# A change to a kernel

A Trainium2 kernel in raw Bass. Each change is traced through the code before it is run; then its result is given, and at the end why.

## The kernel

This version passes the check below. Parts that the changes do not touch are left out, as marked.

~~~python
from contextlib import ExitStack
import itertools
import numpy as np
import concourse.bass as bass
from concourse import mybir
F32 = mybir.dt.float32
BF16 = mybir.dt.bfloat16
F32R = mybir.dt.float32r
ALU = mybir.AluOpType
ACT = mybir.ActivationFunctionType
AX = mybir.AxisListType
B = 32
T_IMG, T_TXT = 64, 32
T = T_IMG + T_TXT
D = 192
HALF = D // 2
PATCH, CIN = 16, 3
KP = CIN * PATCH * PATCH
KC = KP // 128
NH, DH = 12, 16
HH = NH // 2
HPAD = 32
# ... lines 23 to 27 left out
NS = 64
F = 768
FC = F // 128
GS = 8
NGR = NS // GS
SC = 4
# ... lines 34 to 47 stand in the diff
NPAIR = 2 * B
assert NTILES >= (2 * NTOK + NE * 127) // 128 and UNIT == SC * FC * D
EPS = 1e-5
UNROLL = 4
N_CLOCK = 384
def item(eng, sem, b, per=1):
    eng.wait_ge(sem, b * per + per)
def reused(eng, sem, b, depth, per=1):
    if not isinstance(b, int) or b >= depth:
        eng.wait_ge(sem, b * per - (depth - 1) * per)
def steps(eng, n, stages, unroll=UNROLL, depth=UNROLL):
    last = max(lag for _, lag in stages)
    first = -(-(last + depth) // unroll) * unroll
    for t in range(first):
        for stage, lag in stages:
            if t >= lag:
                stage(t - lag, (t - lag) % unroll)
    end = n // unroll
    with eng.Fori(first // unroll, end) as j:
        for u in range(unroll):
            for stage, lag in stages:
                stage(j * unroll + (u - lag), (u - lag) % unroll)
    for t in range(end * unroll, n + last):
        for stage, lag in stages:
            if t - lag < n:
                stage(t - lag, (t - lag) % unroll)
def few_steps(n, stages, unroll=2):
    for t in range(n + max(lag for _, lag in stages)):
        for stage, lag in stages:
            if 0 <= t - lag < n:
                stage(t - lag, (t - lag) % unroll)
# ... lines 79 to 90 left out
def build(nc, A):
    with ExitStack() as ctx:
        g = Prog(nc)
        def sem(name):
            return ctx.enter_context(nc.semaphore(name))
        def sb(name, shape, dt=F32):
# ... lines 97 to 110 stand in the diff
        g.ring = [g.flat[:, u * UNIT:(u + 1) * UNIT] for u in range(NF)]
        g.raw = g.flat[:, (NF - 2) * UNIT:NF * UNIT]
        g.h = g.flat[0:T, NF * UNIT:].rearrange("p (b d) -> p b d", d=D)
        g.s_e, g.s_hi, g.s_lo, g.s_top, g.s_b1r = (sem(n) for n in ("s_e", "s_hi", "s_lo", "s_top", "s_b1r"))
        g.s_x = [sem(f"s_x{i}") for i in range(NX)]
        g.s_add = sem("s_add")
        g.s_ring = [sem(f"s_ring{i}") for i in range(NU)]
        psum = ctx.enter_context(nc.psum_tensor("psum", [128, 8, 512], F32))
        g.ps = psum
# ... lines 120 to 150 left out
def layernorm_scale(eng_v, eng_s, g, s):
    st = g.stats
    mean, half_diff, var, sq = (g.lnt[:, i, :] for i in range(4))
    if eng_v is not None:
        v = eng_v
        v.tensor_tensor(mean, st[:, :, 1], st[:, :, 4], ALU.add).then_inc(s, 1)
        v.tensor_tensor(half_diff, st[:, :, 1], st[:, :, 4], ALU.subtract).then_inc(s, 1)
# ... lines 158 to 164 left out
        v.reciprocal(g.rstd[:, :], sq).then_inc(s, 1)
        v.wait_ge(s, 8)
        v.scalar_tensor_tensor(g.nmr[:, :], mean, -0.5, g.rstd[:, :], ALU.mult, ALU.mult).then_inc(s, 1)
# ... lines 168 to 192 left out
    for gr in range(NGR):
# ... lines 194 to 197 left out
ORDER = use_order()
TURN = {unit: u for u, unit in enumerate(ORDER)}
def load_unit(sp, A, g, u):
    gr, part = ORDER[u]
    src = A["slot_w1"][2 * gr + part] if part < 2 else A["slot_w2"][2 * gr + part - 2]
    sp.dma_start(g.ring[u % NU], src).then_inc(g.s_ring[u % NU], 16)
# ... lines 204 to 215 left out
def embed(nc, A, g):
    NT = B * T_IMG
    CH = 512
    NCH = NT // CH
# ... lines 220 to 222 left out
    with ExitStack() as ctx:
        def sem(name):
            return g.phase_sem(name)
        def sb(name, shape, dt=F32):
            return ctx.enter_context(nc.sbuf_tensor(name, shape, dt))
# ... lines 228 to 233 left out
        ones = sb("ones_e", [128, 128])
# ... lines 235 to 237 left out
        s_ones, s_wsign, s_wabs, s_sfps, s_sf = (sem(n) for n in ("e_ones", "e_wsign", "e_wabs", "e_sfps", "e_sf"))
# ... lines 239 to 296 left out
        def _(v):
# ... lines 298 to 301 left out
            def scale_tiles(c):
                for u in range(TPC):
                    v.wait_ge(s_tile, c * TPC + u + 1)
                    for i in range(2):
                        b = c * (2 * TPC) + 2 * u + i
                        v.tensor_tensor(g.h[0:T_IMG, bass.ds(b, 1), :],
                                        g.ps[64 * i:64 * i + 64, u, 0:D].unsqueeze(1),
                                        sf[64 * i:64 * i + 64, :].unsqueeze(1), ALU.mult).then_inc(s_out, 1)
            v.wait_ge(s_txt, 16)
            with v.Fori(0, NCH) as c:
                scale_tiles(c)
                v.wait_ge(s_out, c * SPC + (SPC + 2 * TPC))
                for i in range(SPC):
                    v.bn_stats(g.stats[:, bass.ds(c * SPC + i, 1), :].rearrange("p a s -> p (a s)"),
                               g.h[:, bass.ds(c * SPC + i, 1), :].rearrange("p a d -> p (a d)")).then_inc(s_stats, 1)
            v.wait_ge(s_stats, B)
            layernorm_scale(v, None, g, s_ln)
def attention0(nc, A, g):
    with ExitStack() as ctx:
        def sem(name):
            return g.phase_sem("a_" + name)
        def sb(name, shape, dt=F32):
            return ctx.enter_context(nc.sbuf_tensor("a_" + name, shape, dt))
# ... lines 325 to 354 left out
        scores = g.ps[0:T, 3:6, 0:HG * T].rearrange("p r (h t) -> p r h t", t=T)
        bank_pT = [g.ps[0:T, 6 + r % 2, 0:HG * T] for r in range(NG)]
# ... lines 357 to 363 stand in the diff
            pool.memset(vv[:, :, :, :], 1.0).then_inc(s_vset, 1)
            pool.wait_ge(s_vset, 1)
            pool.memset(xT[HALF:HALF + 1, :, 1, :], 1.0).then_inc(s_set, 1)
            pool.wait_ge(s_w, 7 * 16)
            def norm_input(b, i):
                reused(pool, s_xTp, b, 2)
                pool.tensor_scalar(xn[:, i % 2, :].unsqueeze(1), g.h[:, bass.ds(b, 1), :], g.rstd[:, bass.ds(b, 1)],
                                   g.nmr[:, bass.ds(b, 1)], ALU.mult, ALU.add).then_inc(s_xn, 1)
            def add_bias(b, i):
                item(pool, s_xn, b)
                hb = g.h[:, bass.ds(b, 1), :]
                pool.tensor_tensor(hb, hb, bo[:, :].unsqueeze(1), ALU.add).then_inc(s_bo, 1)
            few_steps(B, [(norm_input, 0), (add_bias, 0)], UNROLL)
        @block.scalar
        def _(act):
# ... lines 379 to 384 left out
            def x_copy(b, i):
                item(act, s_xTp, b)
                reused(act, s_vp, b, 2)
                act.activation(xT[0:HALF, i % 2, :, :],
                               bank_x[0:HALF, 0:2 * T].rearrange("p (k t) -> p k t", k=2), ACT.Copy).then_inc(s_xTs, 1)
            def q_copy(b, i):
                item(act, s_qp, b)
                reused(act, s_sc, b, 2)
                act.activation(qT[:, i % 2, :, :], bank_q[:, :, :], ACT.Copy).then_inc(s_qs, 1)
# ... lines 394 to 399 left out
            def v_copy(b, i):
                item(act, s_vp, b)
                reused(act, s_oTp, b, 4)
                act.activation(vv[:, i, :, 0:DH],
                               bank_x[0:T, 2 * T:2 * T + D].rearrange("p (h d) -> p h d", d=DH), ACT.Copy).then_inc(s_vs, 1)
            def exponent(b, i):
                item(act, s_sub, b)
                act.activation(p[:, i % 2, :, :], p[:, i % 2, :, :], ACT.Exp, scale=DH ** -0.5).then_inc(s_exp, 1)
            def p_copy(b, r):
                act.wait_ge(s_pTp, b * NG + r + 1)
                reused(act, s_oTp, b, 1)
                act.activation(pT[:, r, :, :], bank_pT[r].rearrange("p (h t) -> p h t", t=T), ACT.Copy).then_inc(s_pTs, 1)
# ... lines 412 to 420 left out
        def _(v):
            def residual(b, i):
                item(v, s_op, b)
                item(v, s_bo, b)
                hb = g.h[:, bass.ds(b, 1), :]
                v.tensor_tensor(hb, bank_out.unsqueeze(1), hb, ALU.add).then_inc(s_res, 1)
# ... lines 427 to 432 left out
            def subtract(b, i):
# ... lines 434 to 465 left out
        def _(pe):
# ... lines 467 to 502 left out
            def score(b, i):
                item(pe, s_ks, b)
                reused(pe, s_sub, b, 1)
                for hf in range(2):
                    for r in range(NG):
                        rows = slice(HPAD * r, HPAD * r + HPAD)
# ... lines 509 to 537 left out
                for c in range(2):
                    mm = pe.matmul(bank_out, oT[:, c, :], wo[:, c, :], start=(c == 0), stop=(c == 1))
                mm.then_inc(s_op, 1)
# ... lines 541 to 547 stand in the diff
            return ctx.enter_context(nc.sbuf_tensor("m_" + name, shape, dt))
        g.yT = sb("yT", [128, KQ, SH, B])
        g.combT = sb("combT", [128, B, T])
        dispatch(nc, A, g)
# ... lines 552 to 561 stand in the diff
    NQ = B // CH
    with ExitStack() as ctx:
        def sem(name):
            return g.phase_sem("d_" + name)
        def sb(name, shape, dt=F32):
            return ctx.enter_context(nc.sbuf_tensor("d_" + name, shape, dt))
# ... lines 568 to 594 left out
        def wide(small, n):
            return small.unsqueeze(2).broadcast_to([small.shape[0], small.shape[1], n])
# ... lines 597 to 599 left out
        def _(v):
            v.tensor_scalar(neg_mean[:, :], g.lnt[:, 0, :], -0.5, None, ALU.mult).then_inc(s_neg, 1)
            v.tensor_tensor(t_ms[:, :], g.rstd[:, :], g.rstd[:, :], ALU.mult).then_inc(s_chain, 1)
# ... lines 603 to 615 left out
            v.wait_ge(s_bn, NP)
# ... lines 617 to 619 left out
            v.wait_ge(s_bn, NP + 3)
            v.tensor_tensor(m_a, m_a, m_b, ALU.add).then_inc(s_bn, 1)
            v.wait_ge(s_bn, NP + 4)
# ... lines 623 to 684 left out
        def _(act):
# ... lines 686 to 691 left out
            def square(q, i):
                act.wait_ge(s_u, q * 2 + 1)
                act.activation(junk[:, :].unsqueeze(1), u[:, bass.ds(q * 2, 1), :], ACT.Square,
                               accum_out=ss[:, bass.ds(q * 2, 1)]).then_inc(s_sq, 1)
                act.wait_ge(s_sq, q + 1)
            steps(act, NP, [(x_copy, 1), (square, 0)])
            act.wait_ge(s_bn, NP + 5)
# ... lines 699 to 705 left out
            def turned_copy(q, i):
                item(act, s_cTp, q)
                act.activation(g.combT[:, chunk(q), :], b_cT, ACT.Copy).then_inc(s_cTs, 1)
            def y_copy(q, i):
                item(act, s_yp, q)
                act.activation(g.yT[:, :, :, chunk(q)].rearrange("p k s b -> p b k s"), b_y,
                               ACT.Copy).then_inc(s_ys, 1)
            few_steps(NQ, [(dispatch_exp, 1), (combine_exp, 1), (turned_copy, 2), (y_copy, 3)])
        @block.tensor
        def _(pe):
# ... lines 716 to 723 left out
            def products(q, i):
# ... lines 725 to 749 left out
            def gather(q, i):
                item(pe, s_dTs, q)
                reused(pe, s_ys, q, 1)
                for b in range(CH):
                    for k in range(KQ):
                        for r in range(2):
                            mm = pe.matmul(b_y[64 * r:64 * r + 64, b, k, :], u[:, q * CH + b, 64 * k:64 * k + 64],
# ... lines 757 to 763 stand in the diff
        def sem(name):
            return g.phase_sem("f_" + name)
        def sb(name, shape, dt=F32):
            return ctx.enter_context(nc.sbuf_tensor("f_" + name, shape, dt))
# ... lines 768 to 772 left out
        y2g = sb("y2g", [128, 2, 2, D])
        b2 = sb("b2", [2 * NS, D])
        s_b2w = sem("b2w")
        s_b1, s_b2, s_h1, s_hid_a, s_hid_v, s_hTp, s_hb, s_gelu, s_y2p, s_y2s = (
            sem(n) for n in ("b1", "b2", "h1", "hid_a", "hid_v", "hTp", "hb", "gelu", "y2p", "y2s"))
        s_y2 = sem("y2")
        s_put = [sem(f"put_{i}") for i in range(2)]
# ... lines 780 to 798 stand in the diff
                if part < 2:
                    sp.wait_ge(s_h1, 2 * gr + 2)
                else:
                    sp.wait_ge(s_y2p, 2 * gr + part - 1)
# ... lines 803 to 819 stand in the diff
        def _(act):
            def evacuate(gr):
                for n in range(2):
                    act.wait_ge(s_h1, 2 * gr + n + 1)
                    if gr >= 1:
                        act.wait_ge(s_hTp, 3 * gr)
                    act.activation(hid[:, 0, n * N2:(n + 1) * N2], b_h[n][0], ACT.Copy).then_inc(s_hid_a, 1)
# ... lines 827 to 832 left out
            for gr in range(NGR):
                gelu(gr)
# ... lines 835 to 841 stand in the diff
                for n in range(2):
                    v.wait_ge(s_h1, 2 * gr + n + 1)
                    if gr >= 1:
                        v.wait_ge(s_hTp, 3 * gr)
                    v.tensor_copy(hid[:, 1, n * N2:(n + 1) * N2], b_h[n][1]).then_inc(s_hid_v, 1)
            def add_bias(gr):
# ... lines 848 to 855 left out
            def y_copy(gr):
                v.wait_ge(s_y2p, 2 * gr + 2)
                if gr >= 2:
                    v.wait_ge(s_put[gr % 2], 16 * (gr // 2))
                v.tensor_copy(y2g[:, gr % 2, :, :], g.ps[:, 7, 0:2 * D].rearrange("p (r d) -> p r d", r=2)).then_inc(s_y2s, 1)
# ... lines 861 to 868 left out
        def _(pe):
            def landed(gr, part):
                u = TURN[gr, part]
                pe.wait_ge(g.s_ring[u % NU], 16 * (u // NU + 1))
                return g.ring[u % NU]
            def first(gr):
# ... lines 875 to 878 left out
                for n in range(2):
                    for k in range(KQ):
# ... lines 881 to 887 stand in the diff
            def turn(gr):
                pe.wait_ge(s_hid_a, 2 * gr + 2)
# ... lines 890 to 914 left out
def combine(nc, A, g):
    NB = 8
    with ExitStack() as ctx:
        def sem(name):
            return g.phase_sem("c_" + name)
        s_mm, s_res, s_st, s_ln = (sem(n) for n in ("mm", "res", "st", "ln"))
        block = ctx.enter_context(nc.Block())
        @block.tensor
        def _(pe):
            for b in range(B):
                if b >= NB:
                    pe.wait_ge(s_res, b - NB + 1)
                pe.matmul(g.ps[0:T, b % NB, 0:D], g.combT[:, b, :], g.y2[:, b, :], start=True, stop=True).then_inc(s_mm, 1)
# ... lines 928 to 941 left out
def attention1(nc, A, g):
    with ExitStack() as ctx:
        def sem(name):
            return g.phase_sem("b_" + name)
        def sb(name, shape, dt=F32):
            return ctx.enter_context(nc.sbuf_tensor("b_" + name, shape, dt))
# ... lines 948 to 964 left out
        ones = sb("ones", [HALF, T])
        s_keep, s_hTp, s_hTs, s_gp, s_gs, s_ones, s_cs = (
# ... lines 967 to 1059 left out
        def _(act):
            def norm_input(b, i):
                reused(act, s_xTp, b, 2)
                act.activation(xn[:, i % 2, :], g.h[:, b, :], ACT.Identity, scale=g.rstd[:, b:b + 1],
                               bias=g.nmr[:, b:b + 1]).then_inc(s_xn, 1)
# ... lines 1065 to 1108 left out
        def _(pe):
# ... lines 1110 to 1121 left out
            def transpose_p(b, i):
                item(pe, s_exp, b)
                reused(pe, s_pTs, b, 1)
                pe.transpose(b_pT, p[:, i % 2, :], g.ident[0:T, 0:T]).then_inc(s_pTp, 1)
# ... lines 1126 to 1133 left out
            def project_v(b, i):
# ... lines 1135 to 1137 left out
                mm.then_inc(s_v, 1)
# ... lines 1139 to 1156 left out
            def gate(b, i):
                item(pe, s_hTs, b)
                if isinstance(b, int) and b == 0:
                    pe.wait_ge(s_w, 5 * 16)
                for k in range(2):
                    mm = pe.matmul(b_g, hT[:, i % 2, k, :], wr[:, k, :], start=(k == 0), stop=(k == 1))
                mm.then_inc(s_gp, 1)
            steps(pe, B, [(gate, 7), (transpose_x, 1), (project, 2), (transpose_qk, 3), (transpose_p, 4), (turn_h, 6),
                          (project_v, 2), (score, 3), (attend, 4)])
            pe.wait_ge(s_ones, 1)
            pe.wait_ge(s_gs, B)
            for k in range(2):
                mm = pe.matmul(b_cs, ones[:, :], wr[:, k, :], start=(k == 0), stop=(k == 1))
            mm.then_inc(s_cs, 1)
def route(nc, A, g):
    with ExitStack() as ctx:
        def sem(name):
            return g.phase_sem("r1_" + name)
# ... lines 1175 to 1201 stand in the diff
        b1_lo = sb("b1_lo", [128, NE * F // 128], F32R)
        s_b1, s_b1h, s_b1l = sem("b1"), sem("b1h"), sem("b1l")
        many = sb("many", [T, 128, PART], BF16)
# ... lines 1205 to 1220 stand in the diff
        def _(sp):
            sp.dma_start(A["out"][0:NTOK, :].rearrange("(b t) d -> t b d", t=T), g.h[:, :, :]).then_inc(s_h, 16)
            sp.dma_start(b1s[:, :], A["moe_b1"].rearrange("e (q f) -> (e q) f", f=NE * F // 128)).then_inc(s_b1, 16)
            sp.wait_ge(s_zero, 1)
            sp.dma_start(A["out"][NTOK:NTOK + 128, :], zero[:, 0:D]).then_inc(s_tab, 16)
            sp.dma_start(A["xtab"][NTOK:NTOK + 128, :], zero[:, :]).then_inc(s_tab, 16)
            rows = A["xtab"][0:NTOK, :].rearrange("(b t) d -> t b d", t=T)
            for q in range(4):
# ... lines 1229 to 1236 stand in the diff
            pool.memset(ones[:, :], 1.0).then_inc(s_ones, 1)
            pool.memset(zero[:, :], 0.0).then_inc(s_zero, 1)
            pool.wait_ge(s_b1h, 1)
            pool.tensor_tensor(b1_lo[:, :], b1s[:, :], b1_hi[:, :].bitcast(F32), ALU.subtract).then_inc(s_b1l, 1)
# ... lines 1241 to 1246 left out
        def _(act):
            act.wait_ge(g.s_rw, 64)
            act.activation(many[:, :, :], iota[0:T, :].unsqueeze(2).broadcast_to([T, 128, PART]), ACT.Copy).then_inc(s_many, 1)
            act.activation(number[:, :], iota[0:T, 0:B], ACT.Copy).then_inc(s_many, 1)
            act.wait_ge(s_d, 1)
            act.activation(ex[:, :], ex[:, :], ACT.Exp).then_inc(s_ex, 1)
# ... lines 1253 to 1264 stand in the diff
        def _(v):
            done = [0]
            def link(ins):
                done[0] += 1
                ins.then_inc(s_v, 1)
                v.wait_ge(s_v, done[0])
            def wide(x, n):
                return x.unsqueeze(2).broadcast_to([x.shape[0], x.shape[1], n])
            v.wait_ge(g.s_rw, 64)
            v.wait_ge(s_ones, 1)
            link(v.tensor_tensor(g.lg[:, :, :], g.lg[:, :, :], wide(g.rstd[:, :], NE), ALU.mult))
            link(v.tensor_tensor(key[:, :, :], wide(g.nmr[:, :], NE),
                                 g.colsum[:, :].unsqueeze(1).broadcast_to([T, B, NE]), ALU.mult))
            link(v.tensor_tensor(g.lg[:, :, :], g.lg[:, :, :], key[:, :, :], ALU.add))
            experts = iota[0:T, 0:NE].unsqueeze(1).broadcast_to([T, B, NE])
            for k in range(2):
                src = g.lg if k == 0 else lg2
# ... lines 1282 to 1290 stand in the diff
            v.wait_ge(s_ex, 1)
# ... lines 1292 to 1302 stand in the diff
                                      cnt[:, :, :].rearrange("p e b -> p (e b)"), 0.0, ALU.mult, ALU.add))
            upto_, n_, tiles, ctiles, shift = (e8[:, i, :] for i in range(5))
            start = e8[:, 5, :]
            link(v.tensor_copy(upto_, cum[:, :, B - 1]))
            link(v.memset(start, 0.0))
            link(v.tensor_copy(e8[:, 5, 1:NE], e8[:, 0, 0:NE - 1]))
            link(v.tensor_tensor(n_, upto_, start, ALU.subtract))
            link(v.tensor_scalar(tiles, n_, 1.0 / 128, 127.0 / 128 - 0.5 + 1.0 / 256, ALU.mult, ALU.add))
            link(v.tensor_scalar(tiles, tiles, MAGIC, None, ALU.add))
            link(v.tensor_scalar(tiles, tiles, -MAGIC, None, ALU.add))
# ... lines 1313 to 1323 stand in the diff
            link(v.tensor_scalar(tile[:, :, :], tile[:, :, :], -MAGIC, None, ALU.add))
            link(v.scalar_tensor_tensor(row[:, :, :], tile[:, :, :], -128.0, place[:, :, :], ALU.mult, ALU.add))
            link(v.tensor_copy(tile_b[:, :, :], tile[:, :, :]))
            v.wait_ge(s_many, 2)
            def along(x, n):
                return x.unsqueeze(1).broadcast_to([T, n, PART])
            for q in range(NP):
                i, k = q % 2, q * PART // B
                cols = slice(PART * q % B, PART * q % B + PART)
                if q >= 2:
                    v.wait_ge(s_part, q - 1)
                v.tensor_tensor(occ[:, i, :, :], many[:, 0:NTILES, :], along(tile_b[:, k, cols], NTILES),
                                ALU.is_equal).then_inc(s_occ, 1)
                v.tensor_tensor(ohp[:, i, :, :], many[:, :, :], along(row[:, k, cols], 128), ALU.is_equal).then_inc(s_ohp, 1)
# ... lines 1338 to 1365 stand in the diff
                    mm = pe.matmul(b_list, ohp[:, q % 2, :, j], info[:, q % 2, :, :, j], start=(q == 0 and j == 0),
                                   stop=(q == NP - 1 and j == PART - 1))
                mm.then_inc(s_list if q == NP - 1 else s_part, 1)
def expert_tiles(nc, A, g):
    with ExitStack() as ctx:
        def sem(name):
            return g.phase_sem("x_" + name)
        def sb(name, shape, dt=F32):
            return ctx.enter_context(nc.sbuf_tensor("x_" + name, shape, dt))
        N2 = F // 2
        xg = sb("xg", [128, NX, DX])
# ... lines 1377 to 1379 left out
        hid = sb("hid", [128, F])
        h_hi = sb("h_hi", [128, FC, 128], F32R)
# ... lines 1382 to 1387 stand in the diff
        s_x, s_add = g.s_x, g.s_add
        b_x = g.ps[:, 0, 0:256].rearrange("p (k t) -> p k t", k=2)
        b_h = [g.ps[:, 1 + n, 0:N2] for n in range(2)]
# ... lines 1391 to 1397 left out
        def _(sp):
            sp.dma_start(b2[:, :, :], A["moe_b2"].unsqueeze(0).broadcast_to([128, NE, D])).then_inc(s_b2, 16)
        @block.gpsimd
        def _(pool):
# ... lines 1402 to 1404 left out
            pool.wait_ge(s_one, 1)
            for t in range(NTILES + 4):
# ... lines 1407 to 1412 stand in the diff
                if t == NX - 1:
                    for n in on_pool:
                        pool.wait_ge(g.s_hi, n_early + n + 1)
                        _, full, hi, lo = g.late_pieces[n]
                        pool.tensor_tensor(lo, full, hi.bitcast(F32), ALU.subtract).then_inc(g.s_lo, 1)
                i = t - 4
                if i >= 0:
                    pool.wait_ge(s_ys, i + 1)
                    if i >= 1:
                        pool.wait_ge(s_add, 16 * i)
                    pool.indirect_dma_start(out=A["out"][:, :],
                                            out_offset=bass.IndirectOffsetOnAxis(ap=g.idx[:, i:i + 1], axis=0),
                                            in_=ys[:, i % 2, :], in_offset=None, compute_op=ALU.add).then_inc(s_add, 16)
            pool.wait_ge(s_add, 16 * NTILES)
        @block.scalar
        def _(act):
            def x_copy(i, u):
                item(act, s_xTp, i)
                reused(act, s_h1, i, 1, 2)
                act.activation(x_hi[:, :, :], b_x, ACT.Copy).then_inc(s_xh, 1)
            def relu(i, u):
                reused(act, s_hTp, i, 1, 2)
                act.wait_ge(s_h1, i * 2 + 1)
                act.activation(hid[:, 0:N2], b_h[0], ACT.Relu).then_inc(s_r0, 1)
            def turn_copy(i, u):
                reused(act, s_y, i, 1)
                for n in range(2):
                    act.wait_ge(s_hTp, i * 2 + n + 1)
# ... lines 1441 to 1448 stand in the diff
            for n in on_vector:
                v.wait_ge(g.s_hi, n_early + n + 1)
                _, full, hi, lo = g.late_pieces[n]
                v.tensor_tensor(lo, full, hi.bitcast(F32), ALU.subtract).then_inc(s_lo_v, 1)
            v.wait_ge(s_b2, 16)
            def x_rest(i, u):
                item(v, s_xh, i)
# ... lines 1456 to 1461 stand in the diff
                v.tensor_scalar(hid[:, N2:F], b_h[1], 0.0, None, ALU.max).then_inc(s_r1, 1)
            def turn_rest(i, u):
                for n in range(2):
                    v.wait_ge(s_hh, i * 2 + n + 1)
                    v.tensor_tensor(h_lo[:, 3 * n:3 * n + 3, :], b_hT[n], h_hi[:, 3 * n:3 * n + 3, :].bitcast(F32),
                                    ALU.subtract).then_inc(s_hl, 1)
            def add_bias(i, u):
                e = v.value_load(g.te[0:1, bass.ds(i, 1)], min_val=0, max_val=NE - 1)
                item(v, s_y, i)
                if not isinstance(i, int) or i >= 2:
                    v.wait_ge(s_add, i * 16 - 16)
                v.tensor_tensor(ys[:, u % 2, :].unsqueeze(1), b_y[u % 2][:, 0, :].unsqueeze(1), b2[:, bass.ds(e, 1), :],
# ... lines 1474 to 1480 stand in the diff
            pe.wait_ge(g.s_lo, n_early)
            pe.wait_ge(g.s_b1r, 32)
            regs = [pe.alloc_register(f"tile_expert{u}") for u in range(UNROLL)]
            def pick(i, u):
                pe.reg_load(regs[u], g.te[0:1, bass.ds(i, 1)])
# ... lines 1486 to 1489 left out
            def transpose_x(i, u):
                if isinstance(i, int):
                    pe.wait_ge(s_x[u], 16 * (i // NX + 1))
                else:
                    pe.wait_ge(s_x[u], (i - u) * (16 // NX) + 16)
# ... lines 1495 to 1498 left out
            def first(i, u):
# ... lines 1500 to 1503 left out
                for n in range(2):
# ... lines 1505 to 1507 left out
                    mm.then_inc(s_h1, 1)
# ... lines 1509 to 1531 left out
def lay_out(i):
# ... lines 1533 to 1540 left out
    q = {
# ... lines 1542 to 1544 left out
        "tok_move": np.tile(a["L0_tok_move_bias"], KP // CIN).reshape(KC, 128).T,
        "tok_keep": (kw != 0).astype(np.float32).reshape(KC, 128).T,
        "ident": np.eye(128, dtype=np.float32),
        "head_mask": np.kron(np.ones((HH // 2, 1)), np.kron(np.eye(2), np.ones((DH, 1)))).astype(np.float32),
        "a0_wqk": np.concatenate([np.concatenate([a["L0_attn_Wq"], a["L0_attn_Wk"]], 1),
                                  np.concatenate([a["L0_attn_bq"], a["L0_attn_bk"]])[None]], 0),
# ... lines 1551 to 1558 stand in the diff
    q["slot_w2"] = w2.transpose(1, 0, 4, 2, 3, 5).reshape(2 * NGR, 128, UNIT)
    q["slot_b1"] = a["L0_ffn_fc1_bias"].reshape(2, NGR, SC, FC, 128).transpose(4, 1, 0, 3, 2).reshape(128, NS * FC)
    theta = np.float32(10000.0) ** (-2.0 * np.arange(D // 2, dtype=np.float32) / np.float32(D))
    angle = np.arange(T, dtype=np.float32)[:, None] * theta[None, :].astype(np.float32)
    cos, sin = np.cos(angle).astype(np.float32), np.sin(angle).astype(np.float32)
    q["rope_cos"] = np.tile(np.repeat(cos, 2, axis=1), (1, 2))
# ... lines 1565 to 1572 left out
    q["iota"] = np.tile(np.arange(128, dtype=np.float32), (128, 1))
# ... lines 1574 to 1584 left out
def declare(nc, arrays):
    A = {k: nc.dram_tensor(f"in_{k}", v.shape, mybir.dt.from_np(v.dtype), kind="ExternalInput").ap()
         for k, v in arrays.items()}
    A["out"] = nc.dram_tensor("out_h", (NTOK + 128, D), F32, kind="ExternalOutput").ap()
    A["ytab"] = nc.dram_tensor("ytab", (NS, B, D), F32, kind="Internal").ap()
    A["xtab"] = nc.dram_tensor("xtab", (NTOK + 128, DX), F32, kind="Internal").ap()
# ... lines 1591 to 1599 left out
~~~

## The check

Each version is built for the chip and then run in the instruction-level simulator with its race detector on. The run must end, and the outputs must be finite and agree with the reference within bounds. A version can fail by a data race, a semaphore race, a deadlock, NaN or inf, wrong values, a read of memory that it has not written, or a refusal by the build. The simulator fills memory that was never written with NaN and refuses most reads of bytes that still belong to an earlier tile. The race detector takes semaphore waits and drains, with what follows from them, as order. Queue order serves between TensorE's matmuls and transposes, except in the row-tile case below; on another engine it does not order a compute instruction's write after an earlier compute instruction's read, whatever the distance. It also counts as data races, when nothing orders them, two engines on one PSUM bank and 32-partition quadrant, reads included; two matmuls from different row tiles of one tiling mode into one bank and quadrant; and two Pool instructions in which different Q7 cores both read or both write the same 16 partitions, the cores being counted from each operand's start partition. A wait on an engine's compute instruction covers its earlier compute instructions. Most reads of SBUF or PSUM bytes last written under another tensor's name are refused, padding included.

## Change 1, to the kernel above

~~~diff
--- before.py
+++ after.py
@@ -34,14 +34,16 @@
 SH = NS // 2
 KQ = D // 64
 UNIT = 2 * KQ * F
-NU = 6
+NEARLY = 6
+NU = NEARLY + 1
 PER = 4
 NE = 8
 NW1, NW2K = NE * F, NE * D
 NW2 = FC * NW2K
 NW = 2 * NW1 + NW2
 PIECE = F
-DX = 4 * 64
+DK = 4 * 64
+DX = DK + 4
 NTILES = 55
 NTOK = B * T
 NX = 4
@@ -97,14 +99,14 @@
             return ctx.enter_context(nc.sbuf_tensor(name, shape, dt))
         g.ident = sb("ident", [128, 128])
         g.idx = sb("idx", [128, NTILES], mybir.dt.uint32)
-        g.cw = sb("cw", [128, NTILES])
+        g.tef = sb("tef", [128, NTILES])
         g.te = sb("te", [128, NTILES], mybir.dt.int32)
         g.s_const = sem("s_const")
         g.stats = sb("stats", [T, B, 6])
         g.rstd = sb("rstd", [T, B])
         g.nmr = sb("nmr", [T, B])
         g.lnt = sb("lnt", [T, 4, B])
-        NF = NU - 1
+        NF = NEARLY - 1
         assert NW + NW2K == NF * UNIT and 4 * NW2K == B * D
         held = ExitStack()
         g.flat = held.enter_context(nc.sbuf_tensor("flat", [128, NF * UNIT + B * D], F32))
@@ -357,7 +359,7 @@
         block = ctx.enter_context(nc.Block())
         @block.sync
         def _(sp):
-            for u in range(NU):
+            for u in range(NEARLY):
                 load_unit(sp, A, g, u)
         @block.gpsimd
         def _(pool):
@@ -541,7 +543,7 @@
             steps(pe, B, [(values, 4), (score, 2), (transpose_x, 0), (turn_first, 3), (output, 4), (project_q, 1), (turn_last, 3),
                           (project_kv, 1)])
             pe.wait_ge(s_sub, B)
-            keep_clock(pe, g, 6)
+            keep_clock(pe, g, 3)
 def soft_moe(nc, A, g):
     with ExitStack() as ctx:
         def sb(name, shape, dt=F32):
@@ -552,10 +554,10 @@
         g.y2 = sb("y2", [128, B, D])
         slot_ffn(nc, A, g)
         combine(nc, A, g)
-def keep_clock(pe, g, n):
+def keep_clock(pe, g, n, cols=N_CLOCK):
     pe.wait_ge(g.s_ring[0], 16)
     for _ in range(n):
-        pe.matmul(g.ps[:, 3, 0:N_CLOCK], g.ident[:, :], g.ring[0][:, 0:N_CLOCK], start=True, stop=True)
+        pe.matmul(g.ps[:, 3, 0:cols], g.ident[:, :], g.ring[0][:, 0:cols], start=True, stop=True)
 def dispatch(nc, A, g):
     NP = B // 2
     CH = 4
@@ -757,7 +759,11 @@
                                            dT[:, i, b, SH * r:SH * (r + 1)], start=True, stop=True,
                                            tile_position=(0, 64 * r))
                 mm.then_inc(s_yp, 1)
-            few_steps(NP, [(transpose_x, 0), (products, 1)])
+            def fill(q, i):
+                if q < CH:
+                    keep_clock(pe, g, 1, N_CLOCK // 2)
+            keep_clock(pe, g, 4)
+            few_steps(NP, [(transpose_x, 0), (fill, 0), (products, 1)])
             few_steps(NQ, [(transpose_logits, 0), (transpose_weights, 2), (gather, 3)])
 def slot_ffn(nc, A, g):
     with ExitStack() as ctx:
@@ -780,19 +786,21 @@
         b_h = [[g.ps[:, 2 * n + r, 0:N2] for r in range(2)] for n in range(2)]
         b_hT = [g.ps[:, 4 + q, :] for q in range(3)]
         b_y = [g.ps[:, 7, r * D:(r + 1) * D] for r in range(2)]
+        g.ring.append(g.y2[:, :, :].rearrange("p b d -> p (b d)")[:, 0:UNIT])
+        assert ORDER[NU * (NGR * PER // NU) - 1] == (NGR - 1, 1)
         block = ctx.enter_context(nc.Block())
         def put_last(eng, r):
             eng.wait_ge(s_y2s, NGR)
-            s0 = SH * r + SC * (NGR - 1)
-            eng.dma_start(g.y2[s0:s0 + SC, :, :], y2g[:, (NGR - 1) % 2, r, :]).then_inc(s_y2, 16)
+            eng.dma_start(g.y2[SH * r + NGR - 1:SH * (r + 1):NGR, :, :], y2g[:, (NGR - 1) % 2, r, :]).then_inc(s_y2, 16)
         @block.sync
         def _(sp):
             sp.dma_start(b1[:, :, :, :], A["slot_b1"].rearrange("p (g k c) -> p g k c", g=NGR, k=NCK)).then_inc(s_b1, 16)
+            load_unit(sp, A, g, NEARLY)
             sp.dma_start(b2[NS:2 * NS, :], A["fc2_b"]).then_inc(s_b2, 16)
-            by_group = A["ytab"].rearrange("(r s) b d -> s b r d", r=2)
+            by_group = A["ytab"].rearrange("(g r c) b d -> g c b r d", g=NGR, r=2)
             def put(gr):
                 sp.wait_ge(s_y2s, gr + 1)
-                sp.dma_start(by_group[SC * gr:SC * gr + SC].rearrange("c b r d -> (c b) r d"),
+                sp.dma_start(by_group[gr].rearrange("c b r d -> (c b) r d"),
                              y2g[:, gr % 2, :, :]).then_inc(s_put[gr % 2], 16)
             for u in range(NU, NGR * PER):
                 gr, part = ORDER[u - NU]
@@ -803,17 +811,20 @@
                 load_unit(sp, A, g, u)
                 if part == PER - 1:
                     put(gr)
-            put(NGR - 2)
-            sp.wait_ge(s_put[0], 16 * NGR // 2)
-            sp.wait_ge(s_put[1], 16 * (NGR // 2 - 1))
-            for r in range(2):
-                rows = slice(SH * r, SH * r + SC * (NGR - 1))
-                sp.dma_start(g.y2[rows, :, :], A["ytab"][rows, :, :]).then_inc(s_y2, 16)
+            put(NGR - 3)
+            sp.wait_ge(s_h1, 2 * NGR)
+            for gr in range(NGR - 1):
+                if gr == NGR - 3:
+                    put(NGR - 2)
+                sp.wait_ge(s_put[gr % 2], 16 * (gr // 2 + 1))
+                sp.dma_start(g.y2[gr:NS:NGR, :, :].rearrange("s b d -> s (b d)"),
+                             A["ytab"][GS * gr:GS * gr + GS, :, :].rearrange("s b d -> s (b d)")).then_inc(s_y2, 16)
             put_last(sp, 0)
-            sp.wait_ge(s_y2, 4 * 16)
+            sp.wait_ge(s_y2, (NGR + 1) * 16)
         @block.gpsimd
         def _(pool):
             pool.wait_ge(s_b2, 16)
+            pool.wait_ge(s_h1, 2 * NGR)
             pool.tensor_copy(g.y2[NS:2 * NS, :, :], b2[NS:2 * NS, :].unsqueeze(1).broadcast_to([NS, B, D])).then_inc(s_b2w, 1)
             pool.wait_ge(s_b2w, 1)
         @block.scalar
@@ -835,7 +846,7 @@
                 if gr + 1 < NGR:
                     evacuate(gr + 1)
             put_last(act, 1)
-            act.wait_ge(s_y2, 4 * 16)
+            act.wait_ge(s_y2, (NGR + 1) * 16)
         @block.vector
         def _(v):
             def evacuate(gr):
@@ -881,7 +892,7 @@
                         for c in range(SC):
                             for r in range(2):
                                 rows = slice(64 * r, 64 * r + 64)
-                                mm = pe.matmul(b_h[n][r][B * c:B * (c + 1), :], g.yT[rows, k, SC * gr + c, :],
+                                mm = pe.matmul(b_h[n][r][B * c:B * (c + 1), :], g.yT[rows, k, NGR * c + gr, :],
                                                w1[c // 2][rows, c % 2, k, n * N2:(n + 1) * N2],
                                                start=(k == 0), stop=(k == KQ - 1), tile_position=(64 * r, B * c))
                     mm.then_inc(s_h1, 1)
@@ -1175,27 +1186,26 @@
         def sb(name, shape, dt=F32):
             return ctx.enter_context(nc.sbuf_tensor("r1_" + name, shape, dt))
         iota, padrow, before, tokid = g.iota, g.padrow, g.before, g.tokid
-        ones = sb("ones", [T, 256])
+        ones = sb("ones", [128, 256])
         key = sb("key", [T, B, NE])
         oh = sb("oh", [T, 2, B, NE])
         both = sb("both", [T, B, NE])
         m = sb("m", [T, 2, B])
         ex = sb("ex", [T, B])
         c = sb("c", [T, 2, B])
-        cnt = sb("cnt", [T, NE, B])
-        cum = sb("cum", [T, NE, B])
-        lg2 = cum[:, :, :].rearrange("p e b -> p (e b)").rearrange("p (b e) -> p b e", e=NE)
-        pos = cum
-        e8 = sb("e8", [T, 6, NE])
+        cnt = sb("cnt", [128, NE, B])
+        cum = sb("cum", [128, NE, B])
+        lg2 = cum[0:T, :, :].rearrange("p e b -> p (e b)").rearrange("p (b e) -> p b e", e=NE)
+        pos = cum[0:T, :, :]
+        e8 = sb("e8", [128, 6, NE])
         place = sb("place", [T, 2, B])
         tile = sb("tile", [T, 2, B])
         row = sb("row", [T, 2, B], BF16)
         tile_b = sb("tile_b", [T, 2, B], BF16)
-        rest = sb("rest", [T, 2, B])
-        c_part = sb("c_part", [T, 3, 2, B], BF16)
         number = sb("number", [T, B], BF16)
+        gates = sb("gates", [T, B, 3])
         NP = 8
-        NCH = 5
+        NCH = 2
         PART = NPAIR // NP
         b1s = sb("b1s", [128, NE * F // 128])
         b1_hi = sb("b1_hi", [128, NE * F // 128], F32R)
@@ -1205,16 +1215,15 @@
         ohp = sb("ohp", [T, 2, 128, PART], BF16)
         occ = sb("occ", [T, 2, NTILES, PART], BF16)
         info = sb("info", [T, 2, NCH, NTILES, PART], BF16)
-        tge = sb("tge", [T, NTILES, NE])
-        tef = sb("tef", [T, NTILES])
+        tge = sb("tge", [128, NTILES, NE])
         lst = sb("lst", [128, 3, NTILES])
         zero = sb("zero", [128, DX])
         s_h, s_zero, s_norm, s_tab = (sem(n) for n in ("h", "zero", "norm", "tab"))
-        s_ones, s_v, s_d, s_ex, s_both, s_pre, s_occ, s_many, s_ohp, s_part, s_list = (
-            sem(n) for n in ("ones", "v", "d", "ex", "both", "pre", "occ", "many", "ohp", "part", "list"))
+        s_ones, s_v, s_d, s_ex, s_both, s_pre, s_occ, s_many, s_ohp, s_part, s_list, s_gates = (
+            sem(n) for n in ("ones", "v", "d", "ex", "both", "pre", "occ", "many", "ohp", "part", "list", "gates"))
         MAGIC = 1.5 * 2 ** 23
         b_intra = g.ps[0:T, 0, 0:256].rearrange("p (e b) -> p e b", e=NE)
-        b_cnt = g.ps[0:T, 1, 0:256].rearrange("p (e b) -> p e b", e=NE)
+        b_cnt = g.ps[:, 1, 0:256].rearrange("p (e b) -> p e b", e=NE)
         b_list = g.ps[:, 2, 0:NCH * NTILES].rearrange("p (c n) -> p c n", c=NCH)
         block = ctx.enter_context(nc.Block())
         @block.sync
@@ -1229,8 +1238,11 @@
                 sp.wait_ge(s_norm, (q + 1) * B // 4)
                 part = slice(q * B // 4, (q + 1) * B // 4)
                 sp.dma_start(rows[:, part, 0:D], g.h[:, part, :]).then_inc(s_tab, 16)
-                sp.dma_start(rows[:, part, D:DX], g.h[:, part, 2 * 64:D]).then_inc(s_tab, 16)
-            sp.wait_ge(s_tab, 10 * 16)
+                sp.dma_start(rows[:, part, D:DK], g.h[:, part, 2 * 64:D]).then_inc(s_tab, 16)
+                if q == 0:
+                    sp.wait_ge(s_gates, 3)
+                    sp.dma_start(rows[:, :, DK:DK + 3], gates[:, :, :]).then_inc(s_tab, 16)
+            sp.wait_ge(s_tab, 11 * 16)
             sp.wait_ge(g.s_b1r, 32)
         @block.gpsimd
         def _(pool):
@@ -1253,12 +1265,10 @@
             act.wait_ge(s_b1, 16)
             act.activation(b1_hi[:, :], b1s[:, :], ACT.Copy).then_inc(s_b1h, 1)
             act.wait_ge(s_h, 16)
-            with act.Fori(0, B // UNROLL) as j:
-                for i in range(UNROLL):
-                    hb = g.h[:, bass.ds(j * UNROLL + i, 1), :]
-                    act.activation(hb, hb, ACT.Identity, scale=g.rstd[:, bass.ds(j * UNROLL + i, 1)],
-                                   bias=g.nmr[:, bass.ds(j * UNROLL + i, 1)]).then_inc(s_norm, 1)
-            act.wait_ge(s_tab, 10 * 16)
+            for b in range(B):
+                act.activation(g.h[:, b, :], g.h[:, b, :], ACT.Identity, scale=g.rstd[:, b:b + 1],
+                               bias=g.nmr[:, b:b + 1]).then_inc(s_norm, 1)
+            act.wait_ge(s_tab, 11 * 16)
             for _, full, hi, _ in g.late_pieces:
                 act.activation(hi, full, ACT.Copy).then_inc(g.s_hi, 1)
         @block.vector
@@ -1282,9 +1292,12 @@
                 link(v.tensor_reduce(m[:, k, :], src[:, :, :], AX.X, ALU.max))
                 link(v.tensor_tensor(key[:, :, :], src[:, :, :], wide(m[:, k, :], NE), ALU.is_equal))
                 link(v.scalar_tensor_tensor(key[:, :, :], key[:, :, :], -float(NE), experts, ALU.mult, ALU.add))
+                if k == 1:
+                    v.wait_ge(s_gates, 1)
                 link(v.tensor_reduce(place[:, 0, :], key[:, :, :], AX.X, ALU.min))
                 link(v.tensor_tensor(oh[:, k, :, :], key[:, :, :], wide(place[:, 0, :], NE), ALU.is_equal))
                 if k == 0:
+                    v.tensor_scalar(gates[:, :, 2], place[:, 0, :], float(NE), None, ALU.add).then_inc(s_gates, 1)
                     link(v.scalar_tensor_tensor(lg2[:, :, :], oh[:, 0, :, :], -1e30, g.lg[:, :, :], ALU.mult, ALU.add))
             v.tensor_tensor(ex[:, :], m[:, 1, :], m[:, 0, :], ALU.subtract).then_inc(s_d, 1)
             v.tensor_tensor(both[:, :, :], oh[:, 0, :, :], oh[:, 1, :, :], ALU.add).then_inc(s_both, 1)
@@ -1292,11 +1305,8 @@
             link(v.tensor_scalar(c[:, 1, :], ex[:, :], 1.0, None, ALU.add))
             link(v.reciprocal(c[:, 0, :], c[:, 1, :]))
             link(v.tensor_tensor(c[:, 1, :], ex[:, :], c[:, 0, :], ALU.mult))
-            link(v.tensor_copy(c_part[:, 0, :, :], c[:, :, :]))
-            link(v.tensor_tensor(rest[:, :, :], c[:, :, :], c_part[:, 0, :, :], ALU.subtract))
-            link(v.tensor_copy(c_part[:, 1, :, :], rest[:, :, :]))
-            link(v.tensor_tensor(rest[:, :, :], rest[:, :, :], c_part[:, 1, :, :], ALU.subtract))
-            link(v.tensor_copy(c_part[:, 2, :, :], rest[:, :, :]))
+            v.tensor_copy(gates[:, :, 0], c[:, 1, :]).then_inc(s_gates, 1)
+            v.tensor_tensor(gates[:, :, 1], c[:, 0, :], c[:, 1, :], ALU.subtract).then_inc(s_gates, 1)
             v.wait_ge(s_pre, 1)
             link(v.tensor_copy(cnt[:, :, :], b_cnt))
             link(v.tensor_tensor_scan(cum[:, :, :].rearrange("p e b -> p (e b)"), ones[:, :],
@@ -1313,11 +1323,11 @@
             link(v.tensor_tensor_scan(ctiles, ones[:, 0:NE], tiles, 0.0, ALU.mult, ALU.add))
             link(v.tensor_tensor(shift, ctiles, tiles, ALU.subtract))
             link(v.scalar_tensor_tensor(shift, shift, 128.0, start, ALU.mult, ALU.subtract))
-            link(v.tensor_tensor(pos[:, :, :], cum[:, :, :], cnt[:, :, :], ALU.subtract))
-            link(v.tensor_tensor(pos[:, :, :], b_intra, pos[:, :, :], ALU.add))
-            link(v.tensor_tensor(pos[:, :, :], pos[:, :, :], wide(shift, B), ALU.add))
+            link(v.tensor_tensor(pos, pos, cnt[0:T, :, :], ALU.subtract))
+            link(v.tensor_tensor(pos, b_intra, pos, ALU.add))
+            link(v.tensor_tensor(pos, pos, wide(shift[0:T, :], B), ALU.add))
             for k in range(2):
-                link(v.tensor_tensor(key[:, :, :], pos[:, :, :].rearrange("p e b -> p b e"), oh[:, k, :, :], ALU.mult))
+                link(v.tensor_tensor(key[:, :, :], pos.rearrange("p e b -> p b e"), oh[:, k, :, :], ALU.mult))
                 link(v.tensor_reduce(place[:, k, :], key[:, :, :], AX.X, ALU.add))
             link(v.tensor_scalar(tile[:, :, :], place[:, :, :], 1.0 / 128, -0.5 + 1.0 / 256, ALU.mult, ALU.add))
             link(v.tensor_scalar(tile[:, :, :], tile[:, :, :], MAGIC, None, ALU.add))
@@ -1338,28 +1348,23 @@
                 v.wait_ge(s_occ, q + 1)
                 v.tensor_scalar(info[:, i, 0, :, :], occ[:, i, :, :], tokid[:, 0:1], None, ALU.mult).then_inc(s_ohp, 1)
                 v.tensor_tensor(info[:, i, 1, :, :], occ[:, i, :, :], along(number[:, cols], NTILES), ALU.mult).then_inc(s_ohp, 1)
-                for n in range(3):
-                    v.tensor_tensor(info[:, i, 2 + n, :, :], occ[:, i, :, :], along(c_part[:, n, k, cols], NTILES),
-                                    ALU.mult).then_inc(s_ohp, 1)
-            link(v.tensor_tensor(tge[:, :, :], wide(iota[0:T, 0:NTILES], NE),
-                                 ctiles.unsqueeze(1).broadcast_to([T, NTILES, NE]), ALU.is_ge))
-            link(v.tensor_reduce(tef[:, :], tge[:, :, :], AX.X, ALU.add))
-            link(v.tensor_scalar(g.te[0:T, :], tef[:, :], float(NE - 1), None, ALU.min))
+            link(v.tensor_tensor(tge[:, :, :], wide(iota[:, 0:NTILES], NE),
+                                 ctiles.unsqueeze(1).broadcast_to([128, NTILES, NE]), ALU.is_ge))
+            link(v.tensor_reduce(g.tef[:, :], tge[:, :, :], AX.X, ALU.add))
+            link(v.tensor_scalar(g.tef[:, :], g.tef[:, :], float(NE - 1), None, ALU.min))
+            link(v.tensor_copy(g.te[:, :], g.tef[:, :]))
             v.wait_ge(s_list, 1)
             link(v.tensor_copy(lst[:, 0, :], b_list[:, 0, :]))
             link(v.tensor_scalar(lst[:, 1, :], lst[:, 0, :], 1.0, None, ALU.min))
             link(v.scalar_tensor_tensor(lst[:, 2, :], b_list[:, 1, :], float(T), lst[:, 0, :], ALU.mult, ALU.add))
             link(v.scalar_tensor_tensor(lst[:, 2, :], lst[:, 1, :], padrow[:, 1:2], lst[:, 2, :], ALU.mult, ALU.add))
             link(v.tensor_scalar(g.idx[:, :], lst[:, 2, :], padrow[:, 0:1], None, ALU.add))
-            link(v.tensor_copy(g.cw[:, :], b_list[:, 2, :]))
-            link(v.tensor_tensor(g.cw[:, :], b_list[:, 3, :], g.cw[:, :], ALU.add))
-            link(v.tensor_tensor(g.cw[:, :], b_list[:, 4, :], g.cw[:, :], ALU.add))
         @block.tensor
         def _(pe):
             pe.wait_ge(s_both, 1)
             flat = both[:, :, :].rearrange("p b e -> p e b")
             pe.matmul(b_intra, before[:, :], flat, start=True, stop=True)
-            pe.matmul(b_cnt, ones[:, 0:T], flat, start=True, stop=True).then_inc(s_pre, 1)
+            pe.matmul(b_cnt, ones[0:T, 0:128], flat, start=True, stop=True).then_inc(s_pre, 1)
             for q in range(NP):
                 pe.wait_ge(s_ohp, (NCH + 1) * (q + 1))
                 for j in range(PART):
@@ -1382,6 +1387,9 @@
         h_lo = sb("h_lo", [128, FC, 128], F32R)
         b2 = sb("b2", [128, NE, D])
         ys = sb("ys", [128, 2, D])
+        mine = sb("mine", [128, UNROLL])
+        cw = sb("cw", [128, UNROLL])
+        s_mine, s_cw = sem("mine"), sem("cw")
         (s_b2, s_mem, s_one, s_lo_v, s_sum, s_xTp, s_xh, s_xl, s_h1, s_r0, s_r1, s_hTp, s_hh, s_hl, s_y, s_ya, s_ys) = (
             sem(n) for n in ("b2", "mem", "one", "lo_v", "sum", "xTp", "xh", "xl", "h1", "r0", "r1", "hTp", "hh", "hl", "y", "ya",
                              "ys"))
@@ -1407,6 +1415,7 @@
                 if t < NTILES:
                     if t >= NX:
                         pool.wait_ge(s_xTp, t - NX + 1)
+                        pool.wait_ge(s_cw, t - NX + 1)
                     pool.indirect_dma_start(out=xg[:, t % NX, :], out_offset=None, in_=A["xtab"][:, :],
                                             in_offset=bass.IndirectOffsetOnAxis(ap=g.idx[:, t:t + 1], axis=0)
                                             ).then_inc(s_x[t % NX], 16)
@@ -1441,8 +1450,8 @@
                     act.activation(h_hi[:, 3 * n:3 * n + 3, :], b_hT[n], ACT.Copy).then_inc(s_hh, 1)
             def weigh(i, u):
                 item(act, s_ya, i)
-                act.activation(ys[:, u % 2, :], ys[:, u % 2, :], ACT.Copy,
-                               scale=g.cw[:, bass.ds(i, 1)]).then_inc(s_ys, 1)
+                item(act, s_cw, i)
+                act.activation(ys[:, u % 2, :], ys[:, u % 2, :], ACT.Copy, scale=cw[:, u:u + 1]).then_inc(s_ys, 1)
             steps(act, NTILES, [(relu, 1), (x_copy, 0), (turn_copy, 1), (weigh, 2)])
         @block.vector
         def _(v):
@@ -1456,6 +1465,13 @@
                 v.tensor_tensor(x_lo[:, 0, :], b_x[:, 0, :], x_hi[:, 0, :].bitcast(F32), ALU.subtract)
                 v.tensor_tensor(x_lo[0:64, 1, :], b_x[0:64, 1, :], x_hi[0:64, 1, :].bitcast(F32),
                                 ALU.subtract).then_inc(s_xl, 1)
+            def gate(i, u):
+                item(v, s_xh, i)
+                v.tensor_tensor(mine[:, u:u + 1], xg[:, u, DK + 2:DK + 3], g.tef[:, bass.ds(i, 1)], ALU.is_equal).then_inc(s_mine, 1)
+                item(v, s_mine, i)
+                reused(v, s_ys, i, UNROLL)
+                v.scalar_tensor_tensor(cw[:, u:u + 1], xg[:, u, DK + 1:DK + 2], mine[:, u:u + 1], xg[:, u, DK:DK + 1],
+                                       ALU.mult, ALU.add).then_inc(s_cw, 1)
             def relu(i, u):
                 reused(v, s_hTp, i, 1, 2)
                 v.wait_ge(s_h1, i * 2 + 2)
@@ -1474,7 +1490,7 @@
                                 ALU.add).then_inc(s_sum, 1)
                 item(v, s_sum, i)
                 v.tensor_tensor(ys[:, u % 2, :], b_y[u % 2][:, 1, :], ys[:, u % 2, :], ALU.add).then_inc(s_ya, 1)
-            steps(v, NTILES, [(relu, 1), (x_rest, 0), (turn_rest, 1), (add_bias, 2)])
+            steps(v, NTILES, [(relu, 1), (x_rest, 0), (turn_rest, 1), (add_bias, 2), (gate, 0)])
         @block.tensor
         def _(pe):
             pe.wait_ge(s_one, 1)
@@ -1551,8 +1567,9 @@
         "a0_wv": np.concatenate([a["L0_attn_Wv"], a["L0_attn_bv"][None]], 0),
         "a0_bo": a["L0_attn_bo"],
     }
-    q.update({"norm_w": a["L0_ffn_norm_weight"], "slots": a["L0_ffn_slots"], "slot_scale": a["L0_ffn_scale"],
-              "fc2_b": a["L0_ffn_fc2_bias"]})
+    by_place = np.arange(NS).reshape(2, NGR, SC).transpose(0, 2, 1).reshape(NS)
+    q.update({"norm_w": a["L0_ffn_norm_weight"], "slots": a["L0_ffn_slots"][by_place],
+              "slot_scale": a["L0_ffn_scale"][by_place], "fc2_b": a["L0_ffn_fc2_bias"][by_place]})
     w1 = a["L0_ffn_fc1_weight"].reshape(2, NGR, 2, 2, KQ, 64, F)
     q["slot_w1"] = w1.transpose(1, 2, 0, 5, 3, 4, 6).reshape(2 * NGR, 128, UNIT)
     w2 = a["L0_ffn_fc2_weight"].reshape(2, NGR, SC, FC, 128, D)
~~~

### Trace

1. Hunks in order.
- Constants: NEARLY=6, NU=7, DK=256, DX=260.
- Globals: `g.cw` becomes `g.tef`, same size; NF stays 5.
- attention0 preloads 6 units; its keep_clock count drops to 3.
- `keep_clock` gains `cols`; dispatch gains warm-up matmuls in bank 3.
- slot_ffn: a seventh ring place inside `g.y2`, a new slot order, new puts and copies to y2, and new s_y2 totals.
- route: ones, cnt, cum, e8 and tge on 128 partitions; gates written to xtab columns 256..258; NCH=2; norm unrolled; s_tab total 11.
- expert_tiles: `mine`, `cw` and a `gate` stage; Pool waits on s_cw.
- lay_out: `by_place` permutes slots, scale and fc2_b.

2. Ring of seven. Unit u uses place u%7 and semaphore u%7, with target 16*(u//7+1). Units 0..5 come from attention0, unit 6 from slot_ffn, and 7..31 from the loop. `g.ring` starts with NF=5 entries, and `load_unit` for u=5 already needed a sixth; its append is not printed. The append in slot_ffn then gives index 6. UNIT = 2*3*768 = 4608 floats, and y2 holds 32*192 = 6144 per partition, so it fits.

3. Could y2 be written while ring[6] is still read? Place 6 holds units 6, 13, 20 and 27, and the assert says ORDER[27] is (7,1). That unit is used by `first(7)`, whose last increment makes s_h1 = 16. sp and Pool both wait `s_h1, 2 * NGR` before writing y2. `put_last` waits s_y2s = 8, which follows second(7), later on TensorE. Every writer is ordered.

4. Puts. The assert fits an order (0,0),(0,1),(1,0),(1,1),(0,2),(0,3)..., in which (g,3) stands at 5+4g for g up to 6. `use_order` is unseen. The loop covers positions 0..24, so puts 0..4 happen inside, then `put(NGR - 3)` is 5, and put 6 comes at gr=5. Waits: gr=0 s_put[0]>=16, gr=4 >=48, gr=5 s_put[1]>=48 (puts 1,3,5), gr=6 s_put[0]>=64 (puts 0,2,4,6). Can increments of two puts mix? y_copy(gr) waits `16 * (gr // 2)`, so put gr follows the completion of put gr-2. Each threshold has one meaning.

5. Deadlock in the tail: put 6 needs y_copy(6), which needs put 4; y_copy(7) needs put 5, issued before the s_h1 wait. All loads are already issued by then. The s_y2 total is 7 copies plus 2 = 9 = NGR+1 on both waiters. It ends.

6. Slot mapping. ytab row is gr*8+4r+c. The copy puts it at partition gr+8*(4r+c) = 32r+8c+gr. put_last uses 32r+7+8c, and yT uses 8c+gr within half r. by_place at 32r+8c+gr holds 32r+4gr+c, the slot that the weights of group gr take. Consistent. The shape of `L0_ffn_scale` is unseen.

7. dispatch warm-up: `keep_clock` writes bank 3 early. The bank assignment of dispatch (568 to 594) is left out, so no collision can be shown or excluded.

8. route gates. After k=0, place = e-8, so gates[2] = e. Does k=1 overwrite place too early? `v.wait_ge(s_gates, 1)` precedes the min. gates[0]=c1 and gates[1]=c0-c1 follow linked writes of c. sp waits s_gates = 3, the exact total. The Exp that this needs is on ScalarE before its norm loop, so no cycle. DMAs on s_tab: 2+8+1 = 11. The norm increments total 32, and the last wait is 32.

9. 128-partition forms. `ones[0:T, 0:128]` as stationary gives a [128,256] count from K=96, in bank 1. ones is fully memset on 128 partitions, and VectorE waits s_ones before s_both, which TensorE waits on. cnt, cum, e8, ctiles and tge are all written on 128 partitions; pos uses 0:T of cum and b_intra on 0:T. lg2 is consumed before the scan rewrites cum. s_ohp gets 3 per q = NCH+1. b_list is 110 columns, within one bank.

10. xtab column 259. Rows 0..NTOK-1 get 0:192, 192:256 and 256:259; column 259 is written only in the pad rows. The gather fetches all 260 columns into xg. Does this spread NaN? The printed compute reads of xg take DK, DK+1 and DK+2; the transposes are left out, but b_x is 256 wide, matching columns 0..255. So the unwritten word is moved by a DMA and no printed computation uses it. Whether the simulator objects to a pure move of unwritten DRAM is not settled by the lines. This is the chief risk.

11. gate arithmetic: mine = (first expert == tile expert); cw = (c0-c1)*mine + c1. This gives c0 or c1; pad rows give 0. In an expert's tile a token has it as first or second choice. Correct in fp32, and te is copied from tef.

12. gate ordering. `item(v, s_xh, i)` follows s_xTp, which follows TensorE's wait on s_x, so the gather has landed. u = i%4 and NX = 4, so the place matches. mine[u] at i against its read at i-4: the s_mine wait in gate(i-1) is for an instruction after cw(i-2), so the read is complete. cw[u] waits s_ys >= i-3, that is weigh(i-4). The regather waits s_cw >= t-3, that is gate(t-4).

13. Progress: VectorE at t=8 runs add_bias(6), then gate(8), needing s_ys 5 = weigh(4), in ScalarE's step 6. weigh(6) needs gate(6), two steps earlier. Gather 8 needs gate(4). add_bias(6) needs scatter 4 at Pool step 8, after gather 8, whose needs are long met. At the end, gate(54) needs weigh(50). No cycle. The added bytes are small (two 16-byte tiles, 64 in xg), and route shrinks.

14. Weighing: every printed wait closes. The riskiest new access is y2 as ring place 6, closed by `sp.wait_ge(s_h1, 2 * NGR)` and the Pool one. What remains is the gathered but unused column 259 and the unseen banks of dispatch. The forecast is a pass, with moderate doubt.

Verdict before the run: it passes the check (chance of passing: 62 in 100).

### Result

The version produced NaN or inf.

~~~text
NonfiniteError: xtab has 128 nan elements, 0.38461538461538464% of the runs that the gather moves
~~~

## Trying a fix

Step 10 found it: column 259 of `xtab`, unwritten in token rows. One gather moves 128 rows of `DX` = 260 elements, 33,280; the message's 128 NaN elements are 0.3846% of them, one per row. The pad rows are zeroed. `gates` needs a defined fourth column, stored too.

~~~diff
--- before.py
+++ after.py
@@ -1204,5 +1204,5 @@
         tile_b = sb("tile_b", [T, 2, B], BF16)
         number = sb("number", [T, B], BF16)
-        gates = sb("gates", [T, B, 3])
+        gates = sb("gates", [T, B, DX - DK])
         NP = 8
         NCH = 2
@@ -1242,5 +1242,5 @@
                 if q == 0:
                     sp.wait_ge(s_gates, 3)
-                    sp.dma_start(rows[:, :, DK:DK + 3], gates[:, :, :]).then_inc(s_tab, 16)
+                    sp.dma_start(rows[:, :, DK:DX], gates[:, :, :]).then_inc(s_tab, 16)
             sp.wait_ge(s_tab, 11 * 16)
             sp.wait_ge(g.s_b1r, 32)
@@ -1298,4 +1298,5 @@
                 link(v.tensor_tensor(oh[:, k, :, :], key[:, :, :], wide(place[:, 0, :], NE), ALU.is_equal))
                 if k == 0:
+                    v.memset(gates[:, :, 3], 0.0)
                     v.tensor_scalar(gates[:, :, 2], place[:, 0, :], float(NE), None, ALU.add).then_inc(s_gates, 1)
                     link(v.scalar_tensor_tensor(lg2[:, :, :], oh[:, 0, :, :], -1e30, g.lg[:, :, :], ALU.mult, ALU.add))
~~~

The three stores for each token row now cover columns 0 to 259, so every gathered word is defined. The memset precedes VectorE's counted writes of `gates`, and sp's wait for `s_gates` at 3 covers it; neither `s_gates` nor the `s_tab` total of 11 changes. `gates` grows by 128 bytes per partition, while `info` shrinks from five parts to two. The stop came at a gather, so a fault in the later gate and weighing stages may still be hidden. Chance of passing: 85 in 100.

The patched version passed the check.

The run confirms that a defined column 259 ends the NaN report; that the outputs on a chip differ is not shown, and the patched version was not run on one. The patch only quiets the check: the word is now written, but no printed line computes with it, and the lines that transpose `xg` are left out. It costs one memset and a fourth `gates` column. Pool could clear that column before its memset of `zero`, which sp already waits for.

## Why change 1 failed

The rule comes from the check: never-written memory holds NaN, and a move reads its source, whether or not any computation uses the word. Before the change `DX` was `4 * 64`, and the two copies of each token row covered it. On a chip only stale bytes would reach column 259 of `xg`; `gate` reads `DK` to `DK + 2` and `b_x` is 256 wide, so likely only the checker objects.

The trace in hindsight. Step 10 found the exact place: "column 259 is written only in the pad rows", and "The gather fetches all 260 columns into xg". It went wrong with the sentence that whether the simulator objects to a pure move "is not settled by the lines". The check's rules settle that point: a version fails by NaN or by a read of memory that it has not written, and a gather with `in_=A["xtab"][:, :]` reads its source. Setting `DX = DK + 4` beside `DK:DK + 3` leaves that word unwritten on every schedule.

Step 14 then lost the weight of step 10, which had called the column "the chief risk". It named `g.y2` as ring place 6 the riskiest new access and kept the column as a remaining doubt. The patched version passes with that ring place and the dispatch warm-up unchanged, so the two other doubts of step 14 hid no fault that this check reports. The totals of `s_y2` in step 5 and `s_tab` in step 8 hold on recounting.

To carry over. When a change widens a DRAM table's row, see that the writes to each row cover every column that the gather moves. A padding word that no computation uses is still read by the move, and this check refuses it where it was never written.
